# A change to a kernel

A Trainium2 kernel in Tile for eight cores. Each change is traced through the code before it is run; then its result is given, and at the end why.

## The inputs

From the reference program:

~~~python
kernel_name = 'mk_seq_preln_d1_jaxref_r8_6cd500'
~~~

The reference program's inputs, by name, type and shape, before any split over the cores:

~~~text
L0_attn_x: bfloat16 [4, 512, 256]
L0_attn_Wq: bfloat16 [256, 256]
L0_attn_Wk: bfloat16 [256, 256]
L0_attn_Wv: bfloat16 [256, 256]
L0_attn_Wo: bfloat16 [256, 256]
L0_attn_lq1: bfloat16 [8]
L0_attn_lk1: bfloat16 [8]
L0_attn_lq2: bfloat16 [8]
L0_attn_lk2: bfloat16 [8]
L0_ffn_router_weight: bfloat16 [16, 256]
L0_ffn_e_bias: bfloat16 [16]
L0_ffn_w_up: bfloat16 [16, 256, 128]
L0_ffn_w_down: bfloat16 [16, 128, 256]
L0_ffn_shared_up: bfloat16 [256, 512]
L0_ffn_shared_down: bfloat16 [512, 256]
~~~

## The kernel

This version passes the check below. Lines that stand in the diff are not repeated here, as marked.

~~~python
import math
import numpy as np
# ... lines 3 to 21 stand in the diff
    x = ins["L0_attn_x"]
# ... lines 23 to 31 stand in the diff
    with ExitStack() as es:
        cst = es.enter_context(tc.sbuf_pool(name="cst", bufs=1))
# ... lines 34 to 41 stand in the diff
        nc.scalar.dma_start(out=xt[:, 2:4], in_=xv[:, 2:4])
        def load_w(name, eng, rows, cols):
            t = cst.tile([128, rows // 128, cols], BF, name=name)
            eng.dma_start(out=t[:], in_=ins[name].rearrange("(k p) c -> p k c", p=128))
# ... lines 46 to 87 stand in the diff
            out=ident[:], in_=ident[:], pattern=[[-1, 128]], compare_op=ALU.is_equal,
            fill=0.0, base=0, channel_multiplier=1,
        )
        epst = cst.tile([128, 1], F32, name="epst")
# ... lines 92 to 173 stand in the diff
                    nc.tensor.matmul(
# ... lines 175 to 276 stand in the diff
            nc.scalar.activation(out=rr_[:], in_=lnr[:], func=AF.Exp, scale=-0.5, bias=lnli[:])
            an = wk.tile([128, 16, 16], BF, name="an")
            nc.vector.tensor_tensor(
# ... lines 280 to 401 stand in the diff
~~~

## The check

Each version is built for the chip and then run in the instruction-level simulator with its race detector on. The run must end, and the outputs must be finite and agree with the reference within bounds. A version can fail by a data race, a semaphore race, a deadlock, NaN or inf, wrong values, a read of memory that it has not written, or a refusal by the build. The simulator fills memory that was never written with NaN and refuses most reads of bytes that still belong to an earlier tile. Tile gives a tile its slot at its first write; tiles of one tag take their slots in the order in which the code first writes them, while other ready work may be reordered; a deadlock over slots is found when the kernel is built.

## Change 1, to the kernel above

~~~diff
--- before.py
+++ after.py
@@ -3,19 +3,34 @@
 import concourse.bass as bass
 import concourse.tile as tile
 from concourse import mybir
+from concourse.libnrt import PhysicalAddress, get_dma_mask_from_physical, logical_to_physical_core_id
 BF = mybir.dt.bfloat16
 F32 = mybir.dt.float32
+I16 = mybir.dt.int16
 ALU = mybir.AluOpType
 AF = mybir.ActivationFunctionType
 AX = mybir.AxisListType
 LAMBDA_INIT = 0.8 - 0.6 * math.exp(-0.3 * 12)
 EPS = 1e-5
+N_WARM = 8
+PE_, ACT_, DVE_ = mybir.EngineType.PE, mybir.EngineType.Activation, mybir.EngineType.DVE
+def route(k, node, logical):
+    first = logical - logical % 8
+    phys = [logical_to_physical_core_id(first + r, node, trn_type="TRN2") for r in range(8)]
+    masks = []
+    for p in phys:
+        free = get_dma_mask_from_physical(p, phys[0])
+        masks.append(sum(1 << e for e in range(16) if free >> e & 1))
+    rank = logical % 8
+    assert phys[rank] == k % 128
+    return rank, PhysicalAddress.from_phys(phys[0]), masks[rank], sum(m.bit_count() for m in masks)
 def input_shard_spec():
     return {"L0_attn_x": (("core_a", "core_b"), None, None)}
 def _mask_table():
     k = np.arange(128)[:, None]
     i = np.arange(64)[None, :]
-    return np.stack([(k <= 64 * h + i) for h in range(2)]).astype(np.float32)
+    big = np.float32(3.3895e38)
+    return np.stack([np.where(k <= 2 * i + h, big, np.float32(0)) for h in range(2)]).astype(np.float32)
 def kernel(tc, ins, outs):
     nc = tc.nc
     out = outs[0]
@@ -23,9 +38,10 @@
     pid = nc.partition_id()
     h = pid % 2
     mask_dram = nc.inline_tensor(_mask_table(), name="mask_tab")
-    hv = np.zeros((128, 4), np.float32)
+    hv = np.zeros((128, 8), np.float32)
     for p in range(128):
-        hv[p, (p % 32) // 8] = 8 ** -0.5
+        hv[p, (p % 32) // 8] = 1.0
+        hv[p, 4 + p // 32] = 1.0
     hv_dram = nc.inline_tensor(hv, name="hv_tab")
     tie_dram = nc.inline_tensor((-np.arange(16, dtype=np.float32) * 2.0 ** -22)[None], name="tie_tab")
     from contextlib import ExitStack
@@ -34,8 +50,15 @@
         wk = es.enter_context(tc.sbuf_pool(name="wk", bufs=2))
         pp = es.enter_context(tc.sbuf_pool(name="pp", bufs=8))
         psc = es.enter_context(tc.psum_pool(name="psc", bufs=2))
-        ppv = es.enter_context(tc.psum_pool(name="ppv", bufs=2))
+        ppo = es.enter_context(tc.psum_pool(name="ppo", bufs=1))
+        ppd = es.enter_context(tc.psum_pool(name="ppd", bufs=1))
         pms = es.enter_context(tc.psum_pool(name="pms", bufs=2))
+        nc.scalar.preload_act_table_set("natural_log_exp_and_others")
+        zt = cst.tile([128, 512], BF, name="zt")
+        nc.vector.memset(zt[:], 0.0)
+        pz_ = ppo.tile([128, 512], F32, name="po")
+        for i in range(N_WARM):
+            nc.tensor.matmul(pz_[:], lhsT=zt[:, 0:128], rhs=zt[:], start=True, stop=True)
         xt = cst.tile([128, 4, 256], BF, name="xt")
         xv = x[0].rearrange("(t p) d -> p t d", p=128)
         nc.sync.dma_start(out=xt[:, 0:2], in_=xv[:, 0:2])
@@ -46,42 +69,9 @@
             return t
         wq = load_w("L0_attn_Wq", nc.sync, 256, 256)
         wkk = load_w("L0_attn_Wk", nc.scalar, 256, 256)
+        hvt = cst.tile([128, 8], F32, name="hvt")
+        nc.sync.dma_start(out=hvt[:], in_=hv_dram[:])
         wv = load_w("L0_attn_Wv", nc.sync, 256, 256)
-        mask = cst.tile([128, 64], BF, name="mask")
-        nc.gpsimd.dma_start(out=mask[:], in_=mask_dram[bass.ds(h, 1)].rearrange("o k i -> (o k) i"))
-        hvt = cst.tile([128, 4], F32, name="hvt")
-        nc.gpsimd.dma_start(out=hvt[:], in_=hv_dram[:])
-        xq = cst.tile([128, 2, 256], BF, name="xq")
-        xqv = x[0].rearrange("(t j hh r) d -> t j hh r d", t=2, j=2, hh=2)
-        for u in range(2):
-            for j in range(2):
-                nc.gpsimd.dma_start(
-                    out=xq[64 * j : 64 * j + 64, u],
-                    in_=xqv[u, j, bass.ds(h, 1)].rearrange("o r d -> (o r) d"),
-                )
-        lv = cst.tile([128, 4, 8], BF, name="lv")
-        for i, n in enumerate(("L0_attn_lq1", "L0_attn_lk1", "L0_attn_lq2", "L0_attn_lk2")):
-            nc.sync.dma_start(out=lv[:, i], in_=ins[n][:].partition_broadcast(128))
-        wo = load_w("L0_attn_Wo", nc.scalar, 256, 256)
-        rw = cst.tile([16, 256], BF, name="rw")
-        nc.sync.dma_start(out=rw[:], in_=ins["L0_ffn_router_weight"][:, :])
-        bias = cst.tile([128, 16], BF, name="bias")
-        nc.sync.dma_start(out=bias[:], in_=ins["L0_ffn_e_bias"][:].partition_broadcast(128))
-        tie = cst.tile([128, 16], F32, name="tie")
-        nc.sync.dma_start(out=tie[:], in_=tie_dram[0].partition_broadcast(128))
-        wup = cst.tile([128, 2, 20, 128], BF, name="wup")
-        wupv = ins["L0_ffn_w_up"].rearrange("e (k p) i -> p k e i", p=128)
-        for k in range(2):
-            nc.sync.dma_start(out=wup[:, k, 0:16], in_=wupv[:, k])
-        nc.sync.dma_start(
-            out=wup[:, :, 16:20].rearrange("p k e i -> p k (e i)"),
-            in_=ins["L0_ffn_shared_up"].rearrange("(k p) i -> p k i", p=128),
-        )
-        wdn = cst.tile([128, 20, 256], BF, name="wdn")
-        nc.sync.dma_start(out=wdn[:, 0:16], in_=ins["L0_ffn_w_down"].rearrange("e i d -> i e d"))
-        nc.sync.dma_start(
-            out=wdn[:, 16:20], in_=ins["L0_ffn_shared_down"].rearrange("(e i) d -> i e d", i=128)
-        )
         ident = cst.tile([128, 128], BF, name="ident")
         nc.gpsimd.memset(ident[:], 1.0)
         nc.gpsimd.affine_select(
@@ -92,82 +82,110 @@
         nc.vector.memset(epst[:], EPS)
         lnli = cst.tile([128, 1], F32, name="lnli")
         nc.vector.memset(lnli[:], math.log(1.0 - LAMBDA_INIT))
-        lp = cst.tile([128, 2, 8], F32, name="lp")
-        lvv = lv[:].rearrange("p (a b) e -> p a b e", b=2)
-        nc.gpsimd.tensor_tensor(out=lp[:], in0=lvv[:, :, 0], in1=lvv[:, :, 1], op=ALU.mult)
-        ls = cst.tile([128, 2], F32, name="ls")
-        nc.vector.tensor_reduce(out=ls[:], in_=lp[:], axis=AX.X, op=ALU.add)
-        le = cst.tile([128, 2], F32, name="le")
-        nc.scalar.activation(out=le[:], in_=ls[:], func=AF.Exp)
-        lam = cst.tile([128, 1], F32, name="lam")
-        nc.vector.scalar_tensor_tensor(
-            out=lam[:], in0=le[:, 1:2], scalar=-LAMBDA_INIT, in1=le[:, 0:1],
-            op0=ALU.add, op1=ALU.subtract,
+        mask = cst.tile([128, 64], BF, name="mask")
+        nc.gpsimd.dma_start(out=mask[:], in_=mask_dram[bass.ds(h, 1)].rearrange("o k i -> (o k) i"))
+        VA = cst.tile([128, 4, 16, 17], BF, name="VA")
+        nc.gpsimd.memset(VA[:, :, :, 16:17], 1.0)
+        PZ = []
+        for i in range(2):
+            pz = cst.tile([128, 16, 128], BF, name=f"PZ{i}")
+            nc.gpsimd.memset(pz[:, :, 0:64], 0.0)
+            PZ.append(pz)
+        wup = cst.tile([128, 2, 20, 128], BF, name="wup")
+        wupv = ins["L0_ffn_w_up"].rearrange("e (k p) i -> p k e i", p=128)
+        wo = load_w("L0_attn_Wo", nc.sync, 256, 256)
+        for k in range(2):
+            nc.sync.dma_start(out=wup[:, k, 0:16], in_=wupv[:, k])
+        lv = cst.tile([128, 4, 8], BF, name="lv")
+        for i, n in enumerate(("L0_attn_lq1", "L0_attn_lk1", "L0_attn_lq2", "L0_attn_lk2")):
+            nc.sync.dma_start(out=lv[:, i], in_=ins[n][:].partition_broadcast(128))
+        rw = cst.tile([16, 256], BF, name="rw")
+        nc.sync.dma_start(out=rw[:], in_=ins["L0_ffn_router_weight"][:, :])
+        nc.sync.dma_start(
+            out=wup[:, :, 16:20].rearrange("p k e i -> p k (e i)"),
+            in_=ins["L0_ffn_shared_up"].rearrange("(k p) i -> p k i", p=128),
         )
-        sgn = cst.tile([128, 8, 2], F32, name="sgn")
-        nc.vector.memset(sgn[:], 1.0)
-        nc.vector.tensor_scalar(out=sgn[:, :, 1], in0=sgn[:, :, 1], scalar1=lam[:, 0:1],
-                                scalar2=None, op0=ALU.mult)
+        wdn = cst.tile([128, 20, 256], BF, name="wdn")
+        nc.sync.dma_start(out=wdn[:, 0:16], in_=ins["L0_ffn_w_down"].rearrange("e i d -> i e d"))
+        nc.sync.dma_start(
+            out=wdn[:, 16:20], in_=ins["L0_ffn_shared_down"].rearrange("(e i) d -> i e d", i=128)
+        )
+        bias = cst.tile([128, 16], BF, name="bias")
+        nc.sync.dma_start(out=bias[:], in_=ins["L0_ffn_e_bias"][:].partition_broadcast(128))
+        tie = cst.tile([128, 16], F32, name="tie")
+        nc.sync.dma_start(out=tie[:], in_=tie_dram[0].partition_broadcast(128))
+        xq = cst.tile([128, 2, 256], BF, name="xq")
+        xqv = x[0].rearrange("(u p hh) d -> u p hh d", u=2, hh=2)
+        for u in range(2):
+            nc.gpsimd.dma_start(out=xq[:, u], in_=xqv[u][:, bass.ds(h, 1)].rearrange("p o d -> p (o d)"))
         xT = cst.tile([128, 2, 512], BF, name="xT")
         KT = cst.tile([128, 2, 512], BF, name="KT")
+        KM = cst.tile([128, 2, 4, 512], BF, name="KM")
+        QS = cst.tile([128, 2, 256], BF, name="QS")
         QM = cst.tile([128, 2, 4, 256], BF, name="QM")
-        VA = cst.tile([128, 4, 16, 17], BF, name="VA")
-        nc.gpsimd.memset(VA[:, :, :, 16:17], 1.0)
-        def layernorm_stats(src, n):
-            st = wk.tile([128, n, 6], F32, name="st")
-            mv = wk.tile([128, n, 2], F32, name="mv")
-            for t in range(n):
-                nc.vector.bn_stats(out=st[:, t], in_=src[:, t])
-                nc.vector.bn_aggr(out=mv[:, t], in_=st[:, t])
-            ln = wk.tile([128, n], F32, name="ln")
-            nc.scalar.activation(out=ln[:], in_=mv[:, :, 1], func=AF.Ln, bias=epst[:])
-            rs = wk.tile([128, n], F32, name="rs")
-            nc.scalar.activation(out=rs[:], in_=ln[:], func=AF.Exp, scale=-0.5)
-            return mv, rs
-        for u in range(2):
-            mv, rs = layernorm_stats(xt[:, 2 * u : 2 * u + 2], 2)
+        mv1 = cst.tile([128, 4, 2], F32, name="mv1")
+        ln1 = cst.tile([128, 4], F32, name="ln1")
+        rs1 = cst.tile([128, 4], F32, name="rs1")
+        st1 = cst.tile([128, 4, 6], F32, name="st1")
+        def p_stats(t):
+            nc.vector.bn_stats(out=st1[:, t], in_=xt[:, t])
+        def p_rstd(u):
+            for t in (2 * u, 2 * u + 1):
+                nc.vector.bn_aggr(out=mv1[:, t], in_=st1[:, t])
+            s = slice(2 * u, 2 * u + 2)
+            nc.scalar.activation(out=ln1[:, s], in_=mv1[:, s, 1], func=AF.Ln, bias=epst[:])
+            nc.scalar.activation(out=rs1[:, s], in_=ln1[:, s], func=AF.Exp, scale=-0.5)
+        def p_xT(u):
             xh = wk.tile([128, 2, 256], BF, name="xh")
-            for t in range(2):
-                nc.vector.tensor_scalar(
-                    out=xh[:, t], in0=xt[:, 2 * u + t], scalar1=mv[:, t, 0:1], scalar2=rs[:, t : t + 1],
-                    op0=ALU.subtract, op1=ALU.mult,
-                )
             pt = pms.tile([128, 2, 256], BF, name="ms")
             for t in range(2):
+                tt = 2 * u + t
+                nc.vector.tensor_scalar(
+                    out=xh[:, t], in0=xt[:, tt], scalar1=mv1[:, tt, 0:1], scalar2=rs1[:, tt : tt + 1],
+                    op0=ALU.subtract, op1=ALU.mult,
+                )
                 for k in range(2):
                     nc.tensor.transpose(
                         pt[:, k, 128 * t : 128 * t + 128], xh[:, t, 128 * k : 128 * k + 128], ident[:]
                     )
-            nc.vector.tensor_copy(out=xT[:, :, 256 * u : 256 * u + 256], in_=pt[:])
-            pq = pms.tile([128, 2, 128], F32, name="ms")
-            xTd = xT[:].rearrange("p k (j r) -> p k j r", r=128)
-            for c in range(2):
-                for k in range(2):
-                    nc.tensor.matmul(
-                        pq[:, c], lhsT=wq[:, k, 128 * c : 128 * c + 128],
-                        rhs=xTd[:, k, 2 * u : 2 * u + 2, bass.ds(h * 64, 64)],
-                        start=(k == 0), stop=(k == 1),
-                    )
+            us = slice(256 * u, 256 * u + 256)
+            if u == 0:
+                nc.scalar.copy(out=xT[:, 1, us], in_=pt[:, 1])
+                nc.vector.tensor_copy(out=xT[:, 0, us], in_=pt[:, 0])
+            else:
+                nc.vector.tensor_copy(out=xT[:, :, us], in_=pt[:])
+        xTd = xT[:].rearrange("p k (i hh) -> p k i hh", hh=2)
+        def p_kq(u, c, pk, pq):
+            us = slice(256 * u, 256 * u + 256)
+            uq = slice(128 * u, 128 * u + 128)
+            cs = slice(128 * c, 128 * c + 128)
+            for k in range(2):
+                nc.tensor.matmul(
+                    pk[:, c], lhsT=wkk[:, k, cs], rhs=xT[:, k, us], start=(k == 0), stop=(k == 1),
+                )
+            for k in range(2):
+                nc.tensor.matmul(
+                    pq[:, c], lhsT=wq[:, k, cs], rhs=xTd[:, k, uq, bass.ds(h, 1)],
+                    start=(k == 0), stop=(k == 1),
+                )
+        def p_masked(u, cs, pk, pq):
+            us = slice(256 * u, 256 * u + 256)
+            uq = slice(128 * u, 128 * u + 128)
+            (nc.scalar.copy if u == 0 else nc.vector.tensor_copy)(out=KT[:, cs, us], in_=pk[:, cs])
+            nc.vector.tensor_scalar(
+                out=QS[:, cs, uq], in0=pq[:, cs], scalar1=8 ** -0.5, scalar2=None, op0=ALU.mult,
+            )
             for v in range(4):
-                eng = nc.vector if v < 2 else nc.scalar
-                if v < 2:
-                    nc.vector.tensor_scalar(
-                        out=QM[:, :, v, 128 * u : 128 * u + 128], in0=pq[:], scalar1=hvt[:, v : v + 1],
-                        scalar2=None, op0=ALU.mult,
-                    )
-                else:
-                    nc.scalar.activation(
-                        out=QM[:, :, v, 128 * u : 128 * u + 128], in_=pq[:], func=AF.Copy,
-                        scale=hvt[:, v : v + 1],
-                    )
-            pk = pms.tile([128, 2, 256], F32, name="ms")
-            for c in range(2):
-                for k in range(2):
-                    nc.tensor.matmul(
-                        pk[:, c], lhsT=wkk[:, k, 128 * c : 128 * c + 128],
-                        rhs=xT[:, k, 256 * u : 256 * u + 256], start=(k == 0), stop=(k == 1),
-                    )
-            nc.scalar.copy(out=KT[:, :, 256 * u : 256 * u + 256], in_=pk[:])
+                nc.vector.tensor_scalar(
+                    out=QM[:, cs, v, uq], in0=QS[:, cs, uq], scalar1=hvt[:, v : v + 1], scalar2=None,
+                    op0=ALU.mult,
+                )
+            for r in range(4):
+                (nc.vector if u == 0 else nc.gpsimd).tensor_scalar(
+                    out=KM[:, cs, r, us], in0=KT[:, cs, us], scalar1=hvt[:, 4 + r : 5 + r], scalar2=None,
+                    op0=ALU.mult,
+                )
+        def p_v(u):
             pv = pms.tile([128, 2, 256], F32, name="ms")
             for t in range(2):
                 for k in range(2):
@@ -175,102 +193,138 @@
                         pv[:, t], lhsT=xT[:, k, 256 * u + 128 * t : 256 * u + 128 * t + 128],
                         rhs=wv[:, k], start=(k == 0), stop=(k == 1),
                     )
-            nc.vector.tensor_copy(
+            (nc.scalar.copy if u == 0 else nc.vector.tensor_copy)(
                 out=VA[:, 2 * u : 2 * u + 2, :, 0:16], in_=pv[:].rearrange("p t (v e) -> p t v e", e=16)
             )
+        with tc.manual_schedule(engines={PE_, ACT_, DVE_}):
+            p_stats(0)
+            p_stats(1)
+            p_rstd(0)
+            p_stats(2)
+            p_stats(3)
+            p_xT(0)
+            p_rstd(1)
+            pk = pms.tile([128, 2, 256], F32, name="ms")
+            pq = ppd.tile([128, 2, 128], F32, name="pd")
+            p_kq(0, 0, pk, pq)
+            p_masked(0, slice(0, 1), pk, pq)
+            p_kq(0, 1, pk, pq)
+            p_v(0)
+        p_masked(0, slice(1, 2), pk, pq)
+        def prep1():
+            p_xT(1)
+            pk = pms.tile([128, 2, 256], F32, name="ms")
+            pq = ppd.tile([128, 2, 128], F32, name="pd")
+            for c in range(2):
+                p_kq(1, c, pk, pq)
+            p_masked(1, slice(0, 2), pk, pq)
+            p_v(1)
+        nlam = cst.tile([128, 1], F32, name="nlam")
         wrT = cst.tile([128, 2, 16], BF, name="wrT")
-        pr = pms.tile([128, 2, 16], BF, name="ms")
-        for k in range(2):
-            nc.tensor.transpose(pr[:, k], rw[:, 128 * k : 128 * k + 128], ident[0:16, 0:16])
-        nc.scalar.copy(out=wrT[:], in_=pr[:])
         biast = cst.tile([128, 16], F32, name="biast")
-        nc.vector.tensor_copy(out=biast[:], in_=bias[:])
+        def small_consts():
+            lp = cst.tile([128, 2, 8], F32, name="lp")
+            lvv = lv[:].rearrange("p (a b) e -> p a b e", b=2)
+            nc.gpsimd.tensor_tensor(out=lp[:], in0=lvv[:, :, 0], in1=lvv[:, :, 1], op=ALU.mult)
+            ls = cst.tile([128, 2], F32, name="ls")
+            nc.vector.tensor_reduce(out=ls[:], in_=lp[:], axis=AX.X, op=ALU.add)
+            le = cst.tile([128, 2], F32, name="le")
+            nc.scalar.activation(out=le[:], in_=ls[:], func=AF.Exp)
+            nc.vector.scalar_tensor_tensor(
+                out=nlam[:], in0=le[:, 1:2], scalar=-LAMBDA_INIT, in1=le[:, 0:1],
+                op0=ALU.add, op1=ALU.subtract,
+            )
+            pr = pms.tile([128, 2, 16], BF, name="ms")
+            for k in range(2):
+                nc.tensor.transpose(pr[:, k], rw[:, 128 * k : 128 * k + 128], ident[0:16, 0:16])
+            nc.vector.tensor_scalar(out=wrT[:], in0=pr[:], scalar1=-1.0, scalar2=None, op0=ALU.mult)
+            nc.gpsimd.tensor_tensor(out=biast[:], in0=bias[:], in1=tie[:], op=ALU.add)
         rms_ss = cst.tile([128, 2, 16], F32, name="rms_ss")
         att = cst.tile([128, 2, 16, 16], F32, name="att")
         y = cst.tile([128, 2, 256], BF, name="y")
-        def attention(u):
-            for half in range(2):
-                r0 = 2 * half
-                po = ppv.tile([128, 2, 2, 4, 17], F32, name="po")
-                started = [False]
-                def pv_mm(P, col, c, rr, v, kb, w):
-                    g = 4 * c + r0 + rr
-                    vh = 2 * g + v // 2
-                    q0 = 128 - w
+        every = cst.tile([128, 2, 8, 256], BF, name="every")
+        def attention(u, c):
+            def apply_mask(ap, n, pool):
+                m = mask[:].unsqueeze(1).to_broadcast([128, n, 64])
+                if not pool:
+                    nc.vector.tensor_tensor(out=ap, in0=ap, in1=m, op=ALU.min)
+                else:
+                    i = ap.bitcast(I16)
+                    nc.gpsimd.tensor_tensor(out=i, in0=i, in1=m.bitcast(I16), op=ALU.min)
+            po = ppo.tile([128, 16, 17], F32, name="po")
+            started = [False]
+            def pv_mm(P, j, kb, hd):
+                nc.tensor.matmul(
+                    po[:, hd], lhsT=P[:, j], rhs=VA[:, kb, 8 * c + hd // 2],
+                    start=not started[0], stop=True, skip_group_check=True,
+                )
+                started[0] = True
+            def odd_unit(kb):
+                ps = psc.tile([128, 4, 4, 64], F32, name="sc")
+                for r in range(4):
                     nc.tensor.matmul(
-                        po[q0:128, c, rr, v], lhsT=P[:, col : col + w], rhs=VA[:, kb, vh],
-                        start=not started[0], stop=True, skip_group_check=True,
-                    )
-                    started[0] = True
-                for kb in range(2 * u + 1):
-                    for c in range(2):
-                        ps = psc.tile([128, 2, 512], F32, name="sc")
-                        for rr in range(2):
-                            r = 32 * (r0 + rr)
-                            nc.tensor.matmul(
-                                ps[:, rr], lhsT=KT[r : r + 32, c, 128 * kb : 128 * kb + 128],
-                                rhs=QM[r : r + 32, c, :, 128 * u : 128 * u + 128],
-                                start=True, stop=True,
-                            )
-                        P = pp.tile([128, 2, 4, 128], BF, name="P")
-                        nc.scalar.activation(
-                            out=P[:].rearrange("p a b q -> p (a b q)"),
-                            in_=ps[:].rearrange("p a n -> p (a n)"), func=AF.Exp,
-                        )
-                        if kb == 2 * u:
-                            nc.vector.tensor_tensor(
-                                out=P[:, :, :, 0:64].rearrange("p a b q -> p (a b) q"),
-                                in0=P[:, :, :, 0:64].rearrange("p a b q -> p (a b) q"),
-                                in1=mask[:].unsqueeze(1).to_broadcast([128, 8, 64]), op=ALU.mult,
-                            )
-                        Pf = P[:].rearrange("p a b q -> p (a b q)")
-                        for rr in range(2):
-                            for v in range(4):
-                                pv_mm(Pf, (rr * 4 + v) * 128, c, rr, v, kb, 128)
-                kb = 2 * u + 1
+                        ps[:, r], lhsT=KM[:, c, r, 128 * kb : 128 * kb + 128],
+                        rhs=QM[:, c, :, 128 * u + 64 : 128 * u + 128],
+                        start=True, stop=True,
+                    )
+                P = PZ[c]
+                nc.scalar.activation(
+                    out=P[:, :, 64:128], in_=ps[:].rearrange("p r v q -> p (r v) q"), func=AF.Exp,
+                )
+                apply_mask(P[:, :, 64:128], 16, u == 1)
+                for hd in range(16):
+                    pv_mm(P, hd, kb, hd)
+            def full_unit(kb, rp):
                 ps = psc.tile([128, 2, 512], F32, name="sc")
                 for rr in range(2):
-                    r = 32 * (r0 + rr)
-                    for c in range(2):
-                        nc.tensor.matmul(
-                            ps[:, rr, 256 * c : 256 * c + 256],
-                            lhsT=KT[r : r + 32, c, 128 * kb : 128 * kb + 128],
-                            rhs=QM[r : r + 32, c, :, 128 * u + 64 : 128 * u + 128],
-                            start=True, stop=True,
-                        )
-                P = pp.tile([128, 16, 64], BF, name="P")
+                    nc.tensor.matmul(
+                        ps[:, rr], lhsT=KM[:, c, 2 * rp + rr, 128 * kb : 128 * kb + 128],
+                        rhs=QM[:, c, :, 128 * u : 128 * u + 128],
+                        start=True, stop=True,
+                    )
+                P = pp.tile([128, 8, 128], BF, name="P")
                 nc.scalar.activation(
                     out=P[:].rearrange("p a q -> p (a q)"),
                     in_=ps[:].rearrange("p a n -> p (a n)"), func=AF.Exp,
                 )
+                if kb == 2 * u:
+                    apply_mask(P[:, :, 0:64], 8, u == 1)
+                for j in range(8):
+                    pv_mm(P, j, kb, 8 * rp + j)
+            def norm(rp):
+                hs = slice(8 * rp, 8 * rp + 8)
+                rec = wk.tile([128, 8], F32, name="rec")
+                nc.vector.reciprocal(out=rec[:], in_=po[:, hs, 16])
+                on = wk.tile([128, 8, 16], F32, name="on")
                 nc.vector.tensor_tensor(
-                    out=P[:], in0=P[:], in1=mask[:].unsqueeze(1).to_broadcast([128, 16, 64]), op=ALU.mult,
-                )
-                Pf = P[:].rearrange("p a q -> p (a q)")
-                for rr in range(2):
-                    for c in range(2):
-                        for v in range(4):
-                            pv_mm(Pf, ((rr * 2 + c) * 4 + v) * 64, c, rr, v, kb, 64)
-                pof = po[:].rearrange("p c rr v e -> p (c rr v) e")
-                rec = wk.tile([128, 16], F32, name="rec")
-                nc.vector.reciprocal(out=rec[:], in_=pof[:, :, 16])
-                nc.vector.tensor_tensor(
-                    out=rec[:], in0=rec[:], in1=sgn[:].rearrange("p a b -> p (a b)"), op=ALU.mult
-                )
-                on = wk.tile([128, 16, 16], F32, name="on")
-                nc.vector.tensor_tensor(
-                    out=on[:], in0=pof[:, :, 0:16],
-                    in1=rec[:].unsqueeze(2).to_broadcast([128, 16, 16]), op=ALU.mult,
-                )
-                onv = on[:].rearrange("p (c a s) e -> p c a s e", c=2, s=2)
-                av = att[:, u].rearrange("p (c hf a) e -> p c hf a e", c=2, hf=2)[:, :, half]
-                nc.vector.tensor_tensor(out=av, in0=onv[:, :, :, 0], in1=onv[:, :, :, 1], op=ALU.add)
-                sq = wk.tile([128, 2, 4, 16], F32, name="sq")
+                    out=on[:], in0=po[:, hs, 0:16],
+                    in1=rec[:].unsqueeze(2).to_broadcast([128, 8, 16]), op=ALU.mult,
+                )
+                onv = on[:].rearrange("p (a s) e -> p a s e", s=2)
+                vs = slice(8 * c + 4 * rp, 8 * c + 4 * rp + 4)
+                av = att[:, u, vs]
+                nc.vector.scalar_tensor_tensor(
+                    out=av, in0=onv[:, :, 1], scalar=nlam[:, 0:1], in1=onv[:, :, 0],
+                    op0=ALU.mult, op1=ALU.add,
+                )
+                sq = wk.tile([128, 4, 16], F32, name="sq")
                 nc.vector.tensor_tensor(out=sq[:], in0=av, in1=av, op=ALU.mult)
-                nc.vector.tensor_reduce(
-                    out=rms_ss[:, u].rearrange("p (c hf a) -> p c hf a", c=2, hf=2)[:, :, half],
-                    in_=sq[:], axis=AX.X, op=ALU.add,
-                )
+                nc.vector.tensor_reduce(out=rms_ss[:, u, vs], in_=sq[:], axis=AX.X, op=ALU.add)
+            if u == 0:
+                full_unit(0, 0)
+                full_unit(0, 1)
+                odd_unit(1)
+                norm(0)
+                norm(1)
+            else:
+                odd_unit(3)
+                for kb in (2, 1, 0):
+                    full_unit(kb, 0)
+                    if kb == 0:
+                        norm(0)
+                    full_unit(kb, 1)
+                norm(1)
+        def att_scale(u):
             lnr = wk.tile([128, 16], F32, name="lnr")
             nc.scalar.activation(out=lnr[:], in_=rms_ss[:, u], func=AF.Ln, scale=1.0 / 16, bias=epst[:])
             rr_ = wk.tile([128, 16], F32, name="rr_")
@@ -280,122 +334,180 @@
                 out=an[:], in0=att[:, u], in1=rr_[:].unsqueeze(2).to_broadcast([128, 16, 16]), op=ALU.mult
             )
             return an
-        def post(u, an):
+        class St:
+            pass
+        def post_a(u):
+            S = St()
+            S.u = u
+            S.tail = u == 1
+            pool, tag = (psc, "sc") if S.tail else (pms, "ms")
+            an = att_scale(u)
             anf = an[:].rearrange("p v e -> p (v e)")
-            pa = pms.tile([128, 2, 128], BF, name="ms")
+            pa = pool.tile([128, 2, 128], BF, name=tag)
             for k in range(2):
                 nc.tensor.transpose(pa[:, k], anf[:, 128 * k : 128 * k + 128], ident[:])
             aT = wk.tile([128, 2, 128], BF, name="aT")
             nc.vector.tensor_copy(out=aT[:], in_=pa[:])
-            pw = pms.tile([128, 256], F32, name="ms")
+            pw = pool.tile([128, 256], F32, name=tag)
             for k in range(2):
                 nc.tensor.matmul(pw[:], lhsT=aT[:, k], rhs=wo[:, k], start=(k == 0), stop=(k == 1))
-            x1 = wk.tile([128, 1, 256], F32, name="x1")
-            nc.vector.tensor_tensor(out=x1[:, 0], in0=pw[:], in1=xq[:, u], op=ALU.add)
-            mv, rs = layernorm_stats(x1[:], 1)
-            x2 = wk.tile([128, 256], F32, name="x2")
-            nc.vector.tensor_scalar(
-                out=x2[:], in0=x1[:, 0], scalar1=mv[:, 0, 0:1], scalar2=rs[:, 0:1],
-                op0=ALU.subtract, op1=ALU.mult,
-            )
+            x1 = S.x1 = wk.tile([128, 256], F32, name="x1")
+            nc.vector.tensor_tensor(out=x1[:], in0=pw[:], in1=xq[:, u], op=ALU.add)
+            st = wk.tile([128, 6], F32, name="st")
+            mv = wk.tile([128, 2], F32, name="mv")
+            nc.vector.bn_stats(out=st[:], in_=x1[:])
+            nc.vector.bn_aggr(out=mv[:], in_=st[:])
             xh = wk.tile([128, 2, 256], BF, name="x2hl")
-            nc.vector.tensor_copy(out=xh[:, 0], in_=x2[:])
-            nc.vector.tensor_tensor(out=xh[:, 1], in0=x2[:], in1=xh[:, 0], op=ALU.subtract)
-            px = pms.tile([128, 2, 2, 128], BF, name="ms")
+            nc.vector.tensor_scalar(out=xh[:, 0], in0=x1[:], scalar1=mv[:, 0:1], scalar2=None, op0=ALU.subtract)
+            nc.vector.scalar_tensor_tensor(
+                out=xh[:, 1], in0=x1[:], scalar=mv[:, 0:1], in1=xh[:, 0], op0=ALU.subtract, op1=ALU.subtract,
+            )
+            ln = wk.tile([128, 1], F32, name="ln")
+            nc.scalar.activation(out=ln[:], in_=mv[:, 1:2], func=AF.Ln, bias=epst[:])
+            rs = wk.tile([128, 1], F32, name="rs")
+            nc.scalar.activation(out=rs[:], in_=ln[:], func=AF.Exp, scale=-0.5)
+            rs2 = S.rs2 = wk.tile([128, 1], F32, name="rs2")
+            nc.scalar.activation(out=rs2[:], in_=ln[:], func=AF.Exp, scale=-1.0)
+            x2T = S.x2T = wk.tile([128, 2, 2, 128], BF, name="x2T")
+            px = pool.tile([128, 2, 2, 128], BF, name=tag)
             for s in range(2):
                 for k in range(2):
                     nc.tensor.transpose(px[:, s, k], xh[:, s, 128 * k : 128 * k + 128], ident[:])
-            x2T = wk.tile([128, 2, 2, 128], BF, name="x2T")
-            nc.vector.tensor_copy(out=x2T[:], in_=px[:])
-            plg = pms.tile([128, 16], F32, name="ms")
+                if S.tail and s == 0:
+                    nc.scalar.copy(out=x2T[:, s], in_=px[:, s])
+                else:
+                    nc.vector.tensor_copy(out=x2T[:, s], in_=px[:, s])
+            plg = pool.tile([128, 16], F32, name=tag)
             for i, (s, k) in enumerate(((0, 0), (0, 1), (1, 0), (1, 1))):
                 nc.tensor.matmul(plg[:], lhsT=x2T[:, s, k], rhs=wrT[:, k], start=(i == 0), stop=(i == 3))
             ex = wk.tile([128, 16], F32, name="ex")
-            nc.scalar.activation(out=ex[:], in_=plg[:], func=AF.Exp, scale=-1.0)
+            nc.scalar.activation(out=ex[:], in_=plg[:], func=AF.Exp, scale=rs[:, 0:1])
             scr = wk.tile([128, 16], F32, name="scr")
             nc.vector.tensor_scalar(out=ex[:], in0=ex[:], scalar1=1.0, scalar2=None, op0=ALU.add)
             nc.vector.reciprocal(out=scr[:], in_=ex[:])
-            s_ = wk.tile([128, 4, 4], F32, name="s_")
+            s8 = wk.tile([128, 4, 2, 4], F32, name="s8")
             nc.vector.tensor_tensor(
-                out=s_[:].rearrange("p a b -> p (a b)"), in0=scr[:], in1=biast[:], op=ALU.add
-            )
-            prs = wk.tile([128, 4, 6], F32, name="prs")
-            nc.vector.tensor_tensor(out=prs[:, :, 0:3], in0=s_[:, :, 0:3], in1=s_[:, :, 1:4], op=ALU.add)
-            nc.vector.tensor_tensor(out=prs[:, :, 3:5], in0=s_[:, :, 0:2], in1=s_[:, :, 2:4], op=ALU.add)
-            nc.vector.tensor_tensor(out=prs[:, :, 5:6], in0=s_[:, :, 0:1], in1=s_[:, :, 3:4], op=ALU.add)
+                out=s8[:], in0=scr[:].rearrange("p (g o e) -> p g o e", g=4, o=1).to_broadcast([128, 4, 2, 4]),
+                in1=biast[:].rearrange("p (g o e) -> p g o e", g=4, o=1).to_broadcast([128, 4, 2, 4]), op=ALU.add,
+            )
+            s8f = s8[:].rearrange("p g o e -> p g (o e)")
+            prs = wk.tile([128, 4, 2, 4], F32, name="prs")
+            for d in range(2):
+                nc.vector.tensor_tensor(
+                    out=prs[:, :, d], in0=s8f[:, :, 0:4], in1=s8f[:, :, 1 + d : 5 + d], op=ALU.add
+                )
             gs = wk.tile([128, 8], F32, name="gs")
-            nc.vector.memset(gs[:, 4:8], -1e30)
-            nc.vector.tensor_reduce(out=gs[:, 0:4], in_=prs[:], axis=AX.X, op=ALU.max)
-            nc.vector.tensor_tensor(out=gs[:, 0:4], in0=gs[:, 0:4], in1=tie[:, 0:4], op=ALU.add)
+            nc.gpsimd.memset(gs[:, 4:8], -1e30)
+            nc.vector.tensor_reduce(
+                out=gs[:, 0:4], in_=prs[:].rearrange("p g d e -> p g (d e)"), axis=AX.X, op=ALU.max
+            )
             g8 = wk.tile([128, 8], F32, name="g8")
             nc.vector.max(out=g8[:], in_=gs[:])
             gm = wk.tile([128, 4], F32, name="gm")
             nc.vector.tensor_scalar(out=gm[:], in0=gs[:, 0:4], scalar1=g8[:, 1:2], scalar2=None, op0=ALU.is_ge)
             ms_ = wk.tile([128, 4, 4], F32, name="ms_")
             nc.vector.tensor_tensor(
-                out=ms_[:], in0=s_[:], in1=gm[:].unsqueeze(2).to_broadcast([128, 4, 4]), op=ALU.mult
+                out=ms_[:], in0=s8f[:, :, 0:4], in1=gm[:].unsqueeze(2).to_broadcast([128, 4, 4]), op=ALU.mult
             )
             msf = ms_[:].rearrange("p a b -> p (a b)")
             nc.vector.tensor_tensor(out=msf, in0=msf, in1=tie[:], op=ALU.add)
             m8 = wk.tile([128, 8], F32, name="m8")
             nc.vector.max(out=m8[:], in_=msf)
-            cw = wk.tile([128, 16], F32, name="cw")
+            cb = S.cb = wk.tile([128, 16], BF, name="cb")
             den = wk.tile([128, 1], F32, name="den")
             nc.vector.scalar_tensor_tensor(
-                out=cw[:], in0=msf, scalar=m8[:, 1:2], in1=scr[:], op0=ALU.is_ge, op1=ALU.mult,
-            )
-            nc.vector.tensor_reduce(out=den[:], in_=cw[:], axis=AX.X, op=ALU.add)
+                out=cb[:], in0=msf, scalar=m8[:, 1:2], in1=scr[:], op0=ALU.is_ge, op1=ALU.mult,
+                accum_out=den[:],
+            )
+            w = S.w = wk.tile([128, 1], F32, name="w")
             nc.vector.tensor_scalar(out=den[:], in0=den[:], scalar1=1e-20, scalar2=None, op0=ALU.add)
             nc.vector.reciprocal(out=den[:], in_=den[:])
-            cb = wk.tile([128, 16], BF, name="cb")
-            nc.vector.tensor_scalar(out=cb[:], in0=cw[:], scalar1=den[:, 0:1], scalar2=None, op0=ALU.mult)
-            pd = ppv.tile([128, 256], F32, name="po")
-            for e4 in range(5):
-                ph = pms.tile([128, 4, 128], F32, name="ms")
-                for e in range(4):
+            nc.vector.tensor_tensor(out=w[:], in0=den[:], in1=rs2[:], op=ALU.mult)
+            return S
+        def post_up(S):
+            tail = S.tail
+            pd = S.pd = ppd.tile([128, 2, 256], F32, name="pd")
+            n_g = 8 if tail else 4
+            S.acts = []
+            for e0, n in [(16, 4)] + [(e0, n_g) for e0 in range(0, 16, n_g)]:
+                ph = (psc if tail else pms).tile([128, n, 128], F32, name="sc" if tail else "ms")
+                for e in range(n):
                     for k in range(2):
                         nc.tensor.matmul(
-                            ph[:, e], lhsT=wup[:, k, 4 * e4 + e], rhs=x2T[:, 0, k],
+                            ph[:, e], lhsT=wup[:, k, e0 + e], rhs=S.x2T[:, 0, k],
                             start=(k == 0), stop=(k == 1),
                         )
+                r = wk.tile([128, n, 128], BF, name="r", bufs=6)
+                q = wk.tile([128, n, 128], BF, name="q", bufs=6)
+                if tail:
+                    nc.scalar.activation(out=r[:], in_=ph[:], func=AF.Relu)
+                    if e0 == 16:
+                        nc.vector.tensor_tensor(out=q[:], in0=r[:], in1=r[:], op=ALU.mult)
+                    else:
+                        nc.scalar.activation(out=q[:], in_=r[:], func=AF.Square)
+                else:
+                    nc.vector.tensor_scalar(out=r[:], in0=ph[:], scalar1=0.0, scalar2=None, op0=ALU.max)
+                    nc.gpsimd.tensor_tensor(out=q[:], in0=r[:], in1=r[:], op=ALU.mult)
+                if e0 == 16:
+                    for e in range(4):
+                        nc.tensor.matmul(
+                            pd[:, 1], lhsT=q[:, e], rhs=wdn[:, 16 + e], start=(e == 0), stop=(e == 3),
+                            skip_group_check=True,
+                        )
+                    x1s = S.x1s = wk.tile([128, 256], F32, name="x1s")
+                    nc.vector.scalar_tensor_tensor(
+                        out=x1s[:], in0=pd[:, 1], scalar=S.rs2[:, 0:1], in1=S.x1[:], op0=ALU.mult, op1=ALU.add,
+                    )
+                else:
+                    S.acts += [(e1, q[:, e1 - e0 : e1 - e0 + 4]) for e1 in range(e0, e0 + n_g, 4)]
+        def post_down(S):
+            for e1, q in S.acts:
+                pc = pms.tile([128, 4, 128], F32, name="ms")
+                for e in range(4):
+                    nc.tensor.matmul(
+                        pc[:, e], lhsT=S.cb[:, e1 + e : e1 + e + 1].to_broadcast([128, 128]), rhs=ident[:],
+                        start=True, stop=True,
+                    )
                 a = wk.tile([128, 4, 128], BF, name="a")
-                if e4 < 4:
-                    pc = pms.tile([128, 4, 128], F32, name="ms")
-                    for e in range(4):
-                        ei = 4 * e4 + e
-                        nc.tensor.matmul(
-                            pc[:, e], lhsT=cb[:, ei : ei + 1].to_broadcast([128, 128]), rhs=ident[:],
-                            start=True, stop=True,
-                        )
-                    r = wk.tile([128, 4, 128], BF, name="r")
-                    nc.vector.tensor_scalar(out=r[:], in0=ph[:], scalar1=0.0, scalar2=None, op0=ALU.max)
-                    t1 = wk.tile([128, 4, 128], BF, name="t1")
-                    nc.vector.tensor_tensor(out=t1[:], in0=r[:], in1=pc[:], op=ALU.mult)
-                    nc.vector.tensor_tensor(out=a[:], in0=r[:], in1=t1[:], op=ALU.mult)
+                if S.tail and e1 >= 4:
+                    cbt = wk.tile([128, 4, 128], BF, name="cbt")
+                    nc.scalar.copy(out=cbt[:], in_=pc[:])
+                    nc.vector.tensor_tensor(out=a[:], in0=q, in1=cbt[:], op=ALU.mult)
                 else:
-                    nc.vector.tensor_scalar(out=a[:], in0=ph[:], scalar1=0.0, scalar2=None, op0=ALU.max)
-                    nc.vector.tensor_tensor(out=a[:], in0=a[:], in1=a[:], op=ALU.mult)
+                    nc.vector.tensor_tensor(out=a[:], in0=q, in1=pc[:], op=ALU.mult)
                 for e in range(4):
-                    ei = 4 * e4 + e
                     nc.tensor.matmul(
-                        pd[:], lhsT=a[:, e], rhs=wdn[:, ei], start=(ei == 0), stop=(ei == 19)
-                    )
-            nc.vector.tensor_tensor(out=y[:, u], in0=pd[:], in1=x1[:, 0], op=ALU.add)
-        every = cst.tile([128, 8, 2, 256], BF, name="every")
-        for u in range(2):
-            an = attention(u)
-            post(u, an)
-        with tc.collective(replica_groups=[list(range(8))], shared_outs=[every[:]], sems=1) as cc:
-            (recv,) = cc.sems
-            cc.remote_dma_broadcast_einops(every[:], y[:], remote_sem=recv, repeat="R p u f -> S p R u f")
-            cc.wait_inc(recv, 16, acquire=[every[:]])
-        ov = out.rearrange("b (u j hh r) d -> u j r b hh d", u=2, j=2, hh=2)
-        i = 0
-        for u in range(2):
-            for j in range(2):
-                for b in range(4):
-                    eng = (nc.sync, nc.scalar)[i % 2]
-                    i += 1
-                    eng.dma_start(
-                        out=ov[u, j][:, b], in_=every[64 * j : 64 * j + 64, 2 * b : 2 * b + 2, u],
-                    )
+                        S.pd[:, 0], lhsT=a[:, e], rhs=wdn[:, e1 + e], start=False,
+                        stop=(e1 + e == 15), skip_group_check=True,
+                    )
+            nc.vector.scalar_tensor_tensor(
+                out=y[:, S.u], in0=S.pd[:, 0], scalar=S.w[:, 0:1], in1=S.x1s[:], op0=ALU.mult, op1=ALU.add,
+            )
+        attention(0, 0)
+        prep1()
+        small_consts()
+        attention(0, 1)
+        S0 = post_a(0)
+        nc.gpsimd.memset(every[:], 0.0)
+        attention(1, 0)
+        attention(1, 1)
+        post_up(S0)
+        post_down(S0)
+        S1 = post_a(1)
+        post_up(S1)
+        post_down(S1)
+        ov = out.rearrange("b (u p hh) d -> u p b (hh d)", u=2, hh=2)
+        with tc.collective(replica_groups=[list(range(8))], shared_outs=[every[:]], sems=2) as cc:
+            for u in range(2):
+                for arm in tc.SwitchCoreId([mybir.EngineType.Pool], n=256):
+                    rank, root, mask_, total = route(int(arm), arm.node_id_4, arm.logical)
+                    cc.remote_dma(
+                        every[:, u, rank], y[:, u], remote_sem=cc.sems[u], pid=root.pnc,
+                        routing_id=root.rid, dma_engine_mask=mask_,
+                    )
+                    if rank == 0:
+                        cc.wait_inc(cc.sems[u], total, acquire=[every[:, u]])
+            for u in range(2):
+                (nc.sync, nc.scalar)[u].dma_start(
+                    out=ov[u], in_=every[:, u].rearrange("p (b hh) d -> p b (hh d)", hh=2)
+                )
~~~

### Trace

1. Hunks in order.
- Imports, `N_WARM`, `route`: physical ids, DMA masks, an increment total. `_mask_table`: 0/1 becomes 0/big, the query rule becomes `k <= 2 * i + h`.
- `hv` grows to 8 columns. PSUM pools: `ppv` goes, `ppo` and `ppd` come with one buffer each. A table preload and eight warm-up matmuls into `po`.
- Loads reordered. `lam`/`sgn` removed at the top, `PZ` added, `xq` re-indexed by parity.
- `KM`, `QS`, `p_*` helpers, a manual-schedule block, `prep1`, `small_consts` (writes `nlam`, `wrT`, `biast`).
- `attention(u, c)` with `odd_unit`, `full_unit`, `norm`. `post_a`, `post_up`, `post_down`. A new call order.
- Collective: `every` becomes [128, 2, 8, 256], two semaphores, sends per rank, one root.

2. PSUM space. `sc` is [128,2,512] F32, 4096 B, two banks, times two buffers: 4. `po` holds 2048 B (`pz_`) or 1088 B: 1. `pd` at [128,2,256] F32 is 2048 B: 1. `ms` at most 2048 B, times two: 2. The sum is 8 banks, exactly the count per partition. The tail's `ph` with n = 8 is 4096 B and matches an `sc` slot; each 128-column matmul stays inside one bank.

3. Mask values. 3.3895e38 rounds to the largest finite bf16, 0x7F7F, so no infinity is formed by the cast on the gpsimd DMA, the queue that may cast. Vector `min` with 0 or big gives 0 or P. On Pool the same `min` runs on int16 views; P is non-negative, so its bit order is its value order, and integers below 2^24 are exact in fp32. All operands are in SBUF, which Pool may touch.

4. Query geometry. Block u holds queries at positions 256u + 2i + h. For `kb == 2 * u`, queries 0..63 need k <= 2i + h and queries 64..127 see every key; `apply_mask(P[:, :, 0:64], 8, ...)` does that. For kb = 2u + 1 only queries 64..127 take part, and `PZ` columns 0:64 are zeros from the gpsimd memset. `xTd[:, k, uq, bass.ds(h, 1)]` and `xqv[u][:, bass.ds(h, 1)]` pick the same parity.

5. Head selection. Column v of `hvt` keeps partitions with (p % 32)//8 = v, column 4 + r those with p // 32 = r. `KM` row r times `QM` entry v leaves head 4r + v. The last one, r = 3, v = 3, is hd 15, with value head 8c + 7 through `8 * c + hd // 2`. This agrees with the former 2·(4c + r) + v//2.

6. Accumulation in `po`. Does one start flag serve 16 heads? `start=not started[0]` is true once per tile. By the Trainium skill's PSUM page, that matmul clears the bits of the whole 2 KiB bank on the quadrants written; M is 128, so all four. Heads 1 to 15 then overwrite on first touch and add afterwards. For u = 0 the order is heads 0..7, 8..15, then the odd unit over 0..15; for u = 1 the odd unit comes first. Both orders sum correctly.

7. Accumulation in `pd`. `pd[:, 1]` opens with `start=(e == 0)` for the shared experts, clearing the bank. `pd[:, 0]` runs wholly with `start=False` and finds clear bits at its first write. The matmuls keep queue order, so the clear precedes.

8. Slots of one-buffer tags. `pd`: pq of u = 0, pq of `prep1`, then S0's `pd`, then S1's. The first is last read in `p_masked(0, slice(1, 2), pk, pq)`, before `prep1`; S0's is read last at the end of `post_down(S0)`, before `post_up(S1)`. `po`: `pz_` has no reader, then four attention tiles in turn, each read out by its own `norm` calls. No cycle appears.

9. Manual block. `ms` order there is pt, pk, pv; pv reuses pt's slot after the two `xT` copies, which precede it on ACT and DVE. `hvt` is DMA-written before use. `p_masked(0, ...)` uses only vector and scalar. This stretch is consistent.

10. New name `nlam`: who writes it before the first read? The removed block formed `lam` and `sgn` before any attention. The new tile is `nlam = cst.tile([128, 1], F32, name="nlam")`, with no memset. Its only writer is inside `small_consts`: `nc.vector.scalar_tensor_tensor(out=nlam[:], ...)`. Its reader is in `norm`: `out=av, in0=onv[:, :, 1], scalar=nlam[:, 0:1]`.

11. Calls in the order executed by Python: `attention(0, 0)`, `prep1()`, `small_consts()`, `attention(0, 1)`. Does `attention(0, 0)` defer its norm? For u = 0 its body is `full_unit(0, 0)`, `full_unit(0, 1)`, `odd_unit(1)`, `norm(0)`, `norm(1)`, all called at once. So two reads of `nlam` are traced before any instruction that writes it.

12. Could scheduling rescue the read? Dependencies come from the traced access history. At the read the history holds no write, so there is no edge from the later write to it; the write in `small_consts` becomes write-after-read and must follow both norms. The tile also gets its slot only at its first write, so at that read it has no written bytes at all. Reordering cannot place the write first. This holds on every core.

13. Consequence. The bytes are unwritten, NaN-filled in the simulator, and would spread into `att[:, 0, 0:8]`. The read itself is the earlier fault.

14. Others moved with it. `wrT` and `biast` are first read in `post_a(0)`, after `small_consts()`. `VA`, `mask` and `PZ` are written before `attention(0, 0)`. `x1s`, `rs2` and `cb` are each written before use. `nlam` stands alone.

15. Tail and collective. `every` is zeroed, then filled by the masked sends; only rank 0 waits, for the total of all mask bits. The inside of `cc.remote_dma` and `SwitchCoreId` is not printed, so nothing is claimed there.

16. Weighing: geometry, banks and tags hold. The certain fault on every schedule is `norm` in `attention(0, 0)` reading `nlam` before its sole writer. The forecast is a read of never-written memory, ahead of any NaN in the output.

Verdict before the run: it reads memory that it has not written, or goes out of bounds (chance of passing: 4 in 100).

### Result

The version read memory that it had not written, or went out of bounds.

~~~text
concourse.bass_interp.WorkerFailure: Worker process crashed during simulation: 1 (exit code 1), 2 (exit code 1), 3 (exit code 1), 4 (exit code 1), 5 (exit code 1), 6 (exit code 1), 7 (exit code 1), 8 (exit code 1)
Worker 1 raised RuntimeError: Attempt to read data for sbuf tensor nlam_253 (id: 37) accessed memory that's uninitialized
(The other workers' errors are in this exception's `raised`, and on stderr.)
~~~

## Trying a fix

Steps 10 to 12 found this fault: `nlam_253` in the message is the tile `nlam`, read by `norm` in `attention(0, 0)` before `small_consts()` writes it. All eight workers exit alike. The repair must trace that writer before the first `norm` that reads `nlam`; swapping the calls keeps its body whole.

~~~diff
--- before.py
+++ after.py
@@ -484,7 +484,7 @@
                 out=y[:, S.u], in0=S.pd[:, 0], scalar=S.w[:, 0:1], in1=S.x1s[:], op0=ALU.mult, op1=ALU.add,
             )
+        small_consts()
         attention(0, 0)
         prep1()
-        small_consts()
         attention(0, 1)
         S0 = post_a(0)
~~~

With `small_consts()` first, both norms wait for the write of `nlam`. Its inputs `lv`, `rw`, `bias`, `tie` and `ident` are filled earlier. No tile is added, so the 8 banks still suffice; `pr` becomes the `ms` tile after `pv`, and the last use of `pk` is traced before it, so no cycle arises. The remaining risk is a hidden fault in the collective, where only rank 0 waits, or in the reordered numerics. Chance of passing: 80 in 100.

The patched version was refused by the build.

~~~text
(TensorTensor: I-522)Source Kernel "test_kernel:timed_kernel"File "kernel.py",line 253 [ERROR] [NCC_EBIR039] Integer operation min with dtype int16 not supported on Pool engine - This operation/dtype combination is not supported on Pool engine. Bitwise ops (and, or, xor, not) are only supported on DVE for 32-bit integers. abs_value_int is a unary op and not valid for TensorTensor.
~~~

### A second try, on top of the first

The run shows no uninitialized read of `nlam`: the build refused this version, and its error is a second fault that the first had hidden. NCC_EBIR039 names I-522, a TensorTensor at line 253, as integer `min` with dtype int16 on Pool. The only printed source is the `else` branch of `apply_mask`: `i = ap.bitcast(I16)`, then `nc.gpsimd.tensor_tensor(... op=ALU.min)`. Both callers select it through `u == 1`, in `odd_unit` and, where `kb == 2 * u`, in `full_unit`. Step 3 checked its arithmetic, not whether Pool offers the operation. The repair needs a supported engine and dtype. The change already masks block 0 with Vector `min` on bf16, so using that form for both blocks keeps the 0/big table; whether Pool takes a bf16 `min` is not shown.

~~~diff
--- before.py
+++ after.py
@@ -7,5 +7,4 @@
 BF = mybir.dt.bfloat16
 F32 = mybir.dt.float32
-I16 = mybir.dt.int16
 ALU = mybir.AluOpType
 AF = mybir.ActivationFunctionType
@@ -245,11 +244,7 @@
         every = cst.tile([128, 2, 8, 256], BF, name="every")
         def attention(u, c):
-            def apply_mask(ap, n, pool):
+            def apply_mask(ap, n):
                 m = mask[:].unsqueeze(1).to_broadcast([128, n, 64])
-                if not pool:
-                    nc.vector.tensor_tensor(out=ap, in0=ap, in1=m, op=ALU.min)
-                else:
-                    i = ap.bitcast(I16)
-                    nc.gpsimd.tensor_tensor(out=i, in0=i, in1=m.bitcast(I16), op=ALU.min)
+                nc.vector.tensor_tensor(out=ap, in0=ap, in1=m, op=ALU.min)
             po = ppo.tile([128, 16, 17], F32, name="po")
             started = [False]
@@ -272,5 +267,5 @@
                     out=P[:, :, 64:128], in_=ps[:].rearrange("p r v q -> p (r v) q"), func=AF.Exp,
                 )
-                apply_mask(P[:, :, 64:128], 16, u == 1)
+                apply_mask(P[:, :, 64:128], 16)
                 for hd in range(16):
                     pv_mm(P, hd, kb, hd)
@@ -289,5 +284,5 @@
                 )
                 if kb == 2 * u:
-                    apply_mask(P[:, :, 0:64], 8, u == 1)
+                    apply_mask(P[:, :, 0:64], 8)
                 for j in range(8):
                     pv_mm(P, j, kb, 8 * rp + j)
~~~

No int16 operation is left in the printed code, and the Vector form computes the same minimum: 0 or P. Both operands start at partition 0 and no tile is added, so banks and slots stand. The build may have stopped at its first refusal, so another unsupported operation could follow, and the simulation has yet to show anything beyond `nlam`, the collective above all. Those hidden risks weigh more than the patch itself. Chance of passing: 80 in 100.

The patched version passed the check.

The pass, in build and simulator and not on a chip, confirms the two repairs together; neither alone is proven. The patch cures both faults. It gives up Pool's share of the masking for block 1, and the `nlam` chain and the router transposes are now traced ahead of the first attention. The first forecast says "only rank 0 waits"; `cc.wait_inc` executes nothing there, and the later reads of `every[:, u]` wait for the count.

## Why change 1 failed

Two rules decide the case. First, Tile builds its edges from the access history in code order, so a writer traced after a reader can only follow it. The check forbids most reads of bytes never written, and `norm`'s read of `nlam` is one of them. The kernel before the change was safe because `lam` and `sgn` were formed ahead of both attention calls.

Second, an operation that is exact on paper must also exist on its engine for its dtype. The build's refusal states this: Pool has no integer `min` on int16 in a TensorTensor. Non-negative bf16 patterns do keep their order as integers, but that only makes the values right. Before the change the masks were multiplied on Vector, by a 0/1 table, so no such operation arose.

If only the second fault were mended, a chip would still be harmed by the first (not run): the read would take whatever bytes lay there as the lambda for `att[:, 0, 0:8]`, since the real value is written afterwards. The second never reaches a chip, because the build refuses it.

The trace in hindsight. The forecast was right, by the right cause: steps 10 to 12 decided it, and they hold. A second fault lay behind it and went unseen.

Step 3 is false where it says that on Pool "the same `min` runs on int16 views": the build refuses that operation. Its argument about bit order concerns values only. Step 16 therefore names only one of two certain faults.

Step 15 is false where it says "only rank 0 waits". `cc.wait_inc` executes nothing and holds no engine; in rank 0's arm it announces the count. The later reads of `every[:, u]` wait for it, and after the join for the largest count over the arms, up to which the join pads the others. This plays no part in either failure.

Recounted: PSUM 4 + 1 + 1 + 2 = 8 banks; r = 3, v = 3 gives hd 15 and value head 8c + 7; two calls of `norm` in `attention(0, 0)` read `nlam`, covering `att[:, 0, 0:8]`.

Step 15 left the insides of `cc.remote_dma` and `SwitchCoreId` open. The first failure did not settle them; the patched version passed with that block unchanged.

To carry over. When a change moves a small constant's computation into a helper called later, list every reader by call order, including those in nested functions that an earlier call already runs, and confirm that the writer is traced before the first of them. When it moves an operation to another engine or dtype, check that the engine offers that pair, apart from whether the arithmetic is exact.
